# A change to a kernel

A Trainium2 kernel in raw Bass. Each change is traced through the code before it is run; then its result is given, and at the end why.

## The inputs

The reference program's inputs, by name, type and shape:

~~~text
x: float32 [512, 1024]
src: int32 [8192]
dst: int32 [8192]
L0_gnn_W_hh: float32 [2048, 1024]
L0_gnn_b_hh: float32 [1024]
L0_gnn_W_oo: float32 [2048, 1024]
L0_gnn_b_oo: float32 [1024]
L0_gnn_W_ho: float32 [2048, 1024]
L0_gnn_b_ho: float32 [1024]
L0_gnn_W_a: float32 [1024, 1]
L0_gnn_b_a: float32 [1]
L0_gnn_W_hn: float32 [2048, 1024]
L0_gnn_b_hn: float32 [1024]
L0_gnn_W_on: float32 [2048, 1024]
L0_gnn_b_on: float32 [1024]
L1_gnn_W: float32 [1024, 1024]
L1_gnn_b: float32 [1024]
~~~

## The kernel

This version passes the check below. Parts that the changes do not touch are left out, as marked.

~~~python
from contextlib import ExitStack
import concourse.bass as bass
from concourse import mybir
P = 128
FB = 512
ALU = mybir.AluOpType
ACT = mybir.ActivationFunctionType
AX = mybir.AxisListType
F32 = mybir.dt.float32
F32R = mybir.dt.float32r
U16 = mybir.dt.uint16
BF16 = mybir.dt.bfloat16
FP16 = mybir.dt.float16
I32 = mybir.dt.int32
U32 = mybir.dt.uint32
E_HH, E_OO = 256, 1280
# ... lines 17 to 20 left out
def gnn_kernel(nc, x, src, dst, W_hh, b_hh, W_oo, b_oo, W_ho, b_ho, W_a, b_a,
               W_hn, b_hn, W_on, b_on, W1t, b1, out):
    N, D = x.shape
    E = src.shape[0]
    NM = N // P
    KT = D // P
    NN = D // FB
    ET = E // P
    T_HH, T_OO = E_HH // P, E_OO // P
    T_HO = ET - T_HH - T_OO
    EARLY = T_HH + T_OO
    assert NM == 4 and KT == 8 and NN == 2 and N == FB and NH == P
    with ExitStack() as ctx:
        def sem(name):
            return ctx.enter_context(nc.semaphore(name))
# ... lines 36 to 38 left out
        def sb(name, shape, dt, size=None, over=None, shift=0):
            width = mybir.dt.size(dt)
            for n in shape[1:]:
                width *= n
            if over is None:
                off = at.get("end", BASE)
                at["end"] = off + -(-(size or width) // 32) * 32
            else:
                off = at[over] + shift
            at[name] = off
            return nc.alloc_sbuf_tensor_at(name, shape, dt, offset=off)
        actT_h = sb("actT_h", [P, KT, N], F32R)
        actT_l = sb("actT_l", [P, KT, N], F32R)
        hrow = sb("hrow", [P, NM, D], F32)
        at["end"] += 4 * 8 * D
        ring_h = sb("ring_h", [P, KT, FB], F32R)
# ... lines 55 to 62 stand in the diff
        OS = 4
        G, TC = 8, 7
        topsum = sb("topsum", [P, NM, D], F32)
        onehot = sb("onehot", [P, OS, 4, N], BF16, over="topsum")
        stage = sb("stage", [P, 4, FB], F32)
        bias2 = sb("bias2", [P, 2, D], F32)
        wa_b = sb("wa_b", [P, D], F32)
        iota_f = sb("iota_f", [P, N], FP16)
        ident = sb("ident", [P, P], F32)
# ... lines 72 to 77 left out
        base = sb("base", [ET, 1], F32)
# ... lines 79 to 84 left out
        newton = sb("newton", [P, 2, N], F32, over="bias2", shift=4 * D)
        pack_i = {g: sb(f"pack{g}_i", [1, GROUPS[g]], I32) for g in (G, TC)}
# ... lines 87 to 95 stand in the diff
        mv = sb("mv", [P, NM, 2], F32)
# ... lines 97 to 112 left out
        assert at["end"] <= nc.sbuf_usable_end
# ... lines 114 to 120 stand in the diff
                  sb("mask_oo", [P, NM, N], BF16, over="bias2", shift=4 * D),
                  sb("mask_hh", [P, NM, N], BF16, over="bias2")]
# ... lines 123 to 130 stand in the diff
        s_idx = sem("edges_loaded")
        s_const = sem("consts_loaded")
        s_bias = sem("bias_loaded")
        s_raw = [sem(f"raw_loaded{i}") for i in range(RAW)]
        s_high = sem("w_high_ready")
        s_low = sem("w_low_ready")
        s_slot = sem("w_slots_free")
        s_bank = sem("table_banks_done")
        s_copied = sem("table_banks_free")
        s_st = [sem(f"stage_stored{i}") for i in range(4)]
        s_hst = sem("h_parts_stored")
        s_hld = [sem(f"h_parts_loaded{m}") for m in range(NM)]
        s_ht = sem("head_rows_joined")
        s_hn = sem("head_weights_used")
        s_hnc = sem("head_banks_done")
        s_mask = sem("masks_ready")
        s_part = sem("onehot_parts_ready")
# ... lines 148 to 150 left out
        s_rsin = sem("rsqrt_input")
# ... lines 152 to 157 stand in the diff
        s_tl = sem("transposed_low")
        s_idxT = sem("edges_transposed")
        s_spanok = sem("edge_blocks_ready")
        s_idxok = sem("edges_ready")
# ... lines 162 to 165 left out
        s_edge = sem("gather_slots_free")
        s_sum = sem("edge_rows_summed")
        s_oh = sem("onehots_ready")
        s_ohu = sem("onehot_slots_free")
        s_seed = sem("inverse_seeds")
        s_kind = sem("kind_counted")
        s_kfree = sem("kind_banks_free")
# ... lines 173 to 177 left out
        s_hr_h = sem("rows_high")
        s_hr_l = sem("rows_low")
# ... lines 180 to 188 left out
        s_outst = [sem(f"out_stored{i}") for i in range(2 * NM)]
# ... lines 190 to 205 stand in the diff
        TP_ATT = TP_H + NM
        TP_Z = TP_ATT + KT
        @block.sync
# ... lines 209 to 224 stand in the diff
            def load_behind_head(w, row, n, used, k):
                sp.wait_ge(s_hn, used * KT + k + 1)
                sp.dma_start(raw[:, k, :], w[row + k * P:row + (k + 1) * P, n * FB:(n + 1) * FB]).then_inc(s_raw[k], 16)
# ... lines 228 to 250 left out
        def _(pool):
# ... lines 252 to 269 left out
            pool.dma_start(wa_b[:, :], W_a.rearrange("d a -> a d").partition_broadcast(P)).then_inc(s_const, 16)
            pool.dma_start(ba[:, :], b_a.rearrange("(a d) -> a d", a=1).partition_broadcast(P)).then_inc(s_const, 16)
            def bias(place, b):
# ... lines 273 to 278 stand in the diff
                pool.wait_ge(s_hr_l, m + 1)
                pool.dma_start(h_lo[m * P:(m + 1) * P, :], hrow_l[:, m, :]).then_inc(s_hst, 16)
            pool.wait_ge(s_idxok, 1)
# ... lines 282 to 290 left out
            def gather_dst(q, kinds):
                c = USE[q, 1]
                slot_free(c)
                pool.indirect_dma_start(out=gath[:, c % GB, :], out_offset=None, in_=tab_b[0:kinds * N, :],
                                        in_offset=bass.IndirectOffsetOnAxis(ap=tabl_i[:, q, 1:2], axis=0)).then_inc(s_ga[c % GB], 16)
            def gather_add(q, kinds):
                c = USE[q, 0]
                pool.wait_ge(s_ga[c % GB], c // GB * 16 + 16)
                pool.indirect_dma_start(out=gath[:, c % GB, :], out_offset=None, in_=tab_b[0:kinds * N, :],
                                        in_offset=bass.IndirectOffsetOnAxis(ap=tabl_i[:, q, 1:2], axis=0),
                                        compute_op=ALU.add).then_inc(s_g[c % GB], 16)
            def tables_landed(kinds):
# ... lines 303 to 311 stand in the diff
                gather_src(q, 1)
            tables_landed(1)
            pool.wait_ge(s_copied, NM + NM * 4)
            for q in range(FIRST):
                if q in PLAIN:
                    gather_dst(q, 1)
# ... lines 318 to 335 stand in the diff
            pool.wait_ge(s_ohu, OS + 2 * ET)
            bias(0, b_hn)
# ... lines 338 to 343 stand in the diff
            bias(0, b1)
        def chunk_done(eng, q):
            eng.wait_ge(s_slot, KT + q * KT + KT)
        def bank_done(eng, q, m):
            if m < NM - 1:
                eng.wait_ge(s_bank, q * (NM - 1) + m + 1)
            else:
# ... lines 351 to 379 stand in the diff
        @block.scalar
        def _(act):
            for j, e in enumerate((src, dst)):
                rows = e.rearrange("(t p) -> t p", p=P)
                to = 0
# ... lines 385 to 390 stand in the diff
            root(0)
            def high(dst, b, count):
                act.wait_ge(s_tp, count)
                nc.scalar.copy(dst, ps[:, b, :]).then_inc(s_th, 1)
            def h_high(k):
                act.wait_ge(s_tp, k + 1)
# ... lines 397 to 403 stand in the diff
                nc.scalar.copy(count_d[:, t, :, :], ps[:, 0:NM, :]).then_inc(s_ccopy, 1)
# ... lines 405 to 415 left out
            def store_b(q):
                for m in range(NM):
                    act.wait_ge(s_copied, NM + q * NM + m + 1)
                    act.dma_start(table(q, m), stage[:, m, :]).then_inc(s_st[m], 16)
# ... lines 420 to 448 stand in the diff
                    act.wait_ge(s_seed, (f - 1) * 6 + j + 1)
                    if f == 1:
                        nc.scalar.activation(place, place, ACT.Ln, bias=ones[:, :]).then_inc(s_seed, 1)
# ... lines 452 to 457 stand in the diff
                        rounds(q * KT + k + AHEAD, q * KT + k + AHEAD + 1)
                    if q == 0 and k >= 4:
                        m = k - 4
                        act.wait_ge(s_norm, m + 1)
                        nc.scalar.activation(hrow_h[:, m, :], hrow[:, m, :], ACT.Relu).then_inc(s_hr_h, 1)
# ... lines 463 to 475 stand in the diff
                    if (q, k) == (LAST_COUNTS, 7):
                        counts(1)
                        counts(2)
# ... lines 479 to 484 left out
                h_high(k)
# ... lines 486 to 492 stand in the diff
            nc.scalar.activation(rs_root[:, :], rs_root[:, :], ACT.Exp, scale=-0.5).then_inc(s_dseed, 1)
# ... lines 494 to 533 left out
        def _(pe):
# ... lines 535 to 537 left out
            def codes(g, size):
                return nc.values_load_multi_w_load_instructions(
                    pack_i[size][0:1, bass.ds(g, 1)], engines=[mybir.EngineType.PE], min_val=0, max_val=8 ** size - 1,
                    skip_runtime_bounds_check_because="the codes are packed on the chip, 3 bits each")[1][0]
# ... lines 542 to 556 left out
            def open_masked(t):
                pe.wait_ge(s_mask, t + 1)
                for b in range(NM):
                    nc.tensor.matmul(ps[:, b, :], ident_b[:, :], mask_b[t][:, b, :], start=True, stop=False, skip_group_check=True)
# ... lines 561 to 574 left out
            def chunk(q, first, ms, bank_free=None, before=None, after=None, counted=False):
                for k in range(KT):
                    if before:
                        before(k)
                    pe.wait_ge(s_low, RAW + q * KT + k + 1)
                    for m in ms:
                        if k == 0 and bank_free:
                            bank_free(m)
                        for i, (w, v) in enumerate(passes(actT_h[:, k, m * P:(m + 1) * P], actT_l[:, k, m * P:(m + 1) * P],
                                                          ring_h[:, k, :], ring_l[:, k, :])):
                            mm = nc.tensor.matmul(ps[:, first + m, :], w, v, start=(k == 0 and i == 0),
                                                  stop=(k == KT - 1 and i == 2))
                        if counted and k == KT - 1 and m < NM - 1:
                            mm.then_inc(s_bank, 1)
                    mm.then_inc(s_slot, 1)
                    if after:
                        after(k)
            def edge_chunk(q, before=None, after=None):
                chunk(q, NM, range(NM), lambda m: pe.wait_ge(s_copied, q * NM + m + 1), before, after, counted=True)
# ... lines 594 to 601 left out
            def last_counts(k):
                for j in range(2):
# ... lines 604 to 611 left out
                    pe.wait_ge(s_oh, q + 1)
                    accumulate(reg[0], t % G, t % OS, 1)
# ... lines 614 to 654 stand in the diff
                        mm = nc.tensor.matmul(ps[:, bank, m:m + 1], adj[:, k, m * P:(m + 1) * P], vector(k), start=(k == 0), stop=(k == NM - 1))
# ... lines 656 to 678 stand in the diff
                    pe.wait_ge(s_dinv, 1)
                    pe.wait_ge(s_copied, base + 5)
                    adj_columns(6, lambda k: dinv[:, k:k + 1])
                pe.wait_ge(s_att, m + 1)
                for k in range(NM):
                    mm = nc.tensor.transpose(ps[:, k, m * P:(m + 1) * P], logit_d[:, 0, m, k * P:(k + 1) * P], ident[:, :])
# ... lines 685 to 744 left out
        def _(dve):
# ... lines 746 to 749 left out
            def step(ins):
                chain[0] += 1
# ... lines 752 to 757 stand in the diff
                nc.vector.tensor_scalar(onehot[:, s, 1, :], iota_f[:, :], node_f[:, q, 2:3], None, ALU.is_equal).then_inc(s_oh, 1)
# ... lines 759 to 788 left out
            def h_low(k):
                dve.wait_ge(s_th, k + 1)
# ... lines 791 to 797 stand in the diff
# ... lines 798 to 802 left out
            sums = [0]
            def edge(q):
                c = USE[q, 0]
                if q in PLAIN:
                    d = USE[q, 1]
                    dve.wait_ge(s_ga[c % GB], c // GB * 16 + 16)
                    dve.wait_ge(s_ga[d % GB], d // GB * 16 + 16)
                    nc.vector.tensor_tensor(gath[:, c % GB, :], gath[:, c % GB, :], gath[:, d % GB, :], ALU.add).then_inc(s_sum, 1)
                    sums[0] += 1
                    dve.wait_ge(s_sum, sums[0])
                else:
# ... lines 814 to 834 stand in the diff
                                                    op0=ALU.max, op1=ALU.mult))
                step(nc.vector.scalar_tensor_tensor(out=logit_d[:, t, c, :], in0=newton[:, :, :], scalar=2.0, in1=logit_d[:, t, c, :],
                                                    op0=ALU.subtract, op1=ALU.mult))
            def make_mask(t):
# ... lines 839 to 845 stand in the diff
                                                   accum_out=mx3[:, t, k:k + 1]).then_inc(s_kfree, 1)
# ... lines 847 to 867 left out
            nc.vector.tensor_scalar(rows_f[:, 2, :], rows_f[:, 1, :], base[:, 0:1], None, ALU.subtract).then_inc(s_idxT, 1)
            for k in range(KT // 2, KT):
# ... lines 870 to 875 stand in the diff
# ... lines 876 to 878 left out
                step(nc.vector.tensor_reduce(pack_f[:, 0:n], code_w[:, 0:g * n].rearrange("p (n t) -> p n t", t=g), AX.X, ALU.add))
                step(nc.vector.tensor_copy(pack_i[g][:, :], pack_f[:, 0:n]))
# ... lines 881 to 895 stand in the diff
                    step(nc.vector.tensor_tensor(adj[:, c, :], adj[:, c, :] if stage_ else count_d[:, 0, c, :], count_d[:, stage_ + 1, c, :], ALU.add))
                else:
                    for k in (2 * half, 2 * half + 1):
                        ins = nc.vector.scalar_tensor_tensor(out=adj[:, k, :], in0=iota_f[:, :], scalar=rowid[:, k:k + 1],
# ... lines 900 to 917 stand in the diff
                    if (q, k) in INVERSE_AT:
# ... lines 919 to 942 stand in the diff
            nc.vector.tensor_scalar(nmx[:, :], mx[:, :], -1.0, None, ALU.mult).then_inc(s_mx, 1)
            q = CH_EDGE + 2
# ... lines 945 to 971 left out
# ... lines 972 to 978 stand in the diff
                if c == 3 and m < NM - 1:
                    dve.wait_ge(s_updbank, ms.index(m) + 1)
# ... lines 981 to 1010 left out
            for k in range(KT):
# ... lines 1012 to 1018 stand in the diff
                            nc.vector.tensor_tensor(top(m, n), top(m, n), bias2[:, 1, n * FB:(n + 1) * FB], ALU.add).then_inc(s_top, 1)
# ... lines 1020 to 1084 left out
~~~

## The check

Each version is built for the chip and then run in the instruction-level simulator with its race detector on. The run must end, and the outputs must be finite and agree with the reference within bounds. A version can fail by a data race, a semaphore race, a deadlock, NaN or inf, wrong values, a read of memory that it has not written, or a refusal by the build. The simulator fills memory that was never written with NaN and refuses most reads of bytes that still belong to an earlier tile.

## Change 1, to the kernel above

~~~diff
--- before.py
+++ after.py
@@ -55,8 +55,8 @@
         ring_l = sb("ring_l", [P, KT, FB], F32R)
         RAW = 8
         raw = sb("raw", [P, RAW, FB], F32)
-        GB = 10
-        gath = sb("gath", [P, GB, D], F32, over="hrow", shift=8 * D)
+        GB = 8
+        gath = sb("gath", [P, GB, D], F32, over="hrow", shift=16 * D)
         rows = sb("rows", [P, NM, D], F32, over="hrow", shift=16 * D)
         logit_d = sb("logit_d", [P, 3, NM, N], F32)
         count_d = sb("count_d", [P, 3, NM, N], U16)
@@ -87,9 +87,10 @@
         node_f = sb("node_f", [P, ET, 3], F32)
         tabl_f = sb("tabl_f", [P, ET, 2], F32, over="logit_d", shift=20 * P)
         tabl_i = sb("tabl_i", [P, ET, 2], U32)
+        hh_i = sb("hh_i", [P, 2 * T_HH], I32)
+        lgh = sb("lgh", [P, T_HH, NN], F32)
         lg = sb("lg", [P, ET], F32)
         lgr = sb("lgr", [P, ET], F32)
-        lgp = sb("lgp", [P, 3, ET], BF16)
         lgs = sb("lgs", [P, 3, ET], F32)
         ba = sb("ba", [P, 1], F32)
         stats = sb("stats", [P, NM, 2, 6], F32)
@@ -114,7 +115,11 @@
         adj = sb("adj", [P, NM, N], F32, over="hrow")
         hrow_l = sb("hrow_l", [P, NM, D], F32R, over="rows")
         hrow_h = sb("hrow_h", [P, NM, D], F32R, over="rows", shift=4 * NM * D)
-        hT = sb("hT", [P, KT, P], F32, over="wa_b")
+        hT = sb("hT", [P, KT, P], F32, over="hrow", shift=8 * D)
+        hh_rows = sb("hh_rows", [P, 2 * T_HH, D], F32, over="topsum")
+        featT = [sb("featT_src", [P, KT, E_HH], F32, over="hrow", shift=8 * D),
+                 sb("featT_dst", [P, KT, E_HH], F32, over="stage")]
+        featT_out = sb("featT_out", [P, KT, E_HH], F32, over="logit_d", shift=4 * NM * N)
         attT_h = sb("attT_h", [P, NM, N], F32R, over="logit_d", shift=4 * NM * N)
         attT_l = sb("attT_l", [P, NM, N], F32R, over="logit_d", shift=8 * NM * N)
         mask_b = [sb("mask_ho", [P, NM, N], BF16, over="logit_d", shift=4 * (2 * NM * N + 2 * N)),
@@ -123,8 +128,10 @@
         adj_h = sb("adj_h", [P, NM, N], F32R, over="logit_d")
         adj_l = sb("adj_l", [P, NM, N], F32R, over="count_d")
         ps = ctx.enter_context(nc.psum_tensor("ps", [P, 8, FB], F32))
-        tab_a = nc.dram_tensor("tab_a", [3 * N, D], F32).ap()
-        tab_b = nc.dram_tensor("tab_b", [3 * N, D], F32).ap()
+        tab_a = nc.dram_tensor("tab_a", [2 * N, D], F32).ap()
+        tab_b = nc.dram_tensor("tab_b", [2 * N, D], F32).ap()
+        h_rows = nc.dram_tensor("h_rows", [N, D], F32).ap()
+        hh_dst = nc.dram_tensor("hh_dst", [P, KT * E_HH], F32).ap()
         h_hi = nc.dram_tensor("h_hi", [N, D], F32R).ap()
         h_lo = nc.dram_tensor("h_lo", [N, D], F32R).ap()
         s_x = [sem(f"x_loaded{m}") for m in range(NM)]
@@ -152,6 +159,14 @@
         s_degin = sem("degrees_copied")
         s_dseed = sem("degree_seeds")
         s_root = sem("square_roots")
+        s_hd = sem("h_stored")
+        s_hidx = sem("hh_edges_loaded")
+        s_hg = [sem(f"hh_rows_gathered{i}") for i in range(2 * T_HH)]
+        s_ftp = sem("hh_transposed_banks")
+        s_ft = sem("hh_features_ready")
+        s_fst = sem("hh_dst_stored")
+        s_fld = sem("hh_dst_loaded")
+        s_hhd = sem("hh_banks_read")
         s_norm = sem("h_normed")
         s_tp = sem("transposed_banks")
         s_th = sem("transposed_high")
@@ -190,16 +205,22 @@
         def passes(hi, lo, mh, ml):
             return ((hi, mh), (hi, ml), (lo, mh))
         block = ctx.enter_context(nc.Block())
-        KINDS = ((W_ho, b_ho), (W_oo, b_oo), (W_hh, b_hh))
-        TILES = (T_HO, T_OO, T_HH)
-        CH_EDGE = 3 * 2 * NN
+        CH_HH = 2 * 2 * NN
+        CH_EDGE = CH_HH + 2 * NN
+        TG = T_HO + T_OO
+        HH = [(half, n) for half in range(2) for n in range(NN)]
+        HH_BANK = ((5, 6), (7, 4))
+        def is_split(q):
+            return not CH_HH <= q < CH_EDGE
+        def nth_split(q):
+            return q if q < CH_HH else q - (CH_EDGE - CH_HH)
         hn, on = (W_hn, (0,)), (W_on, (1, 2, 3))
         NODE = [[(w, r, n, ms) for (w, ms), n in order]
                 for r, order in ((0, ((on, 0), (on, 1))), (D, ((hn, 0), (hn, 1), (on, 0), (on, 1))))]
-        PLAIN = [q for q in range(T_HO + T_OO) if q % 2]
-        USES = [(q, e) for q in range(ET) for e in ((0, 1) if q in PLAIN else (0,))]
+        PLAIN = [q for q in range(TG) if q % 2]
+        USES = [(q, e) for q in range(TG) for e in ((0, 1) if q in PLAIN else (0,))]
         USE = {u: c for c, u in enumerate(USES)}
-        ADDED = {q: sum(1 for p in range(q + 1) if p not in PLAIN and USE[p, 0] % GB == USE[q, 0] % GB) for q in range(ET)}
+        ADDED = {q: sum(1 for p in range(q + 1) if p not in PLAIN and USE[p, 0] % GB == USE[q, 0] % GB) for q in range(TG)}
         def h_bank(k):
             return (NM + k) % KT
         TP_H = KT
@@ -209,16 +230,43 @@
         def _(sp):
             for m in range(NM):
                 sp.dma_start(rows[:, m, :], x[m * P:(m + 1) * P, :]).then_inc(s_x[m], 16)
+            def store_rows():
+                for m in range(NM):
+                    sp.wait_ge(s_norm, m + 1)
+                    sp.dma_start(h_rows[m * P:(m + 1) * P, :], hrow[:, m, :]).then_inc(s_hd, 16)
             def load(w, row, n, q, k):
                 sp.wait_ge(s_low, q * KT + k + 1)
                 sp.dma_start(raw[:, k % RAW, :], w[bass.ds(row + k * P, P), n * FB:(n + 1) * FB]).then_inc(s_raw[k % RAW], 16)
-            for t, (w, _) in enumerate(KINDS):
-                with sp.Fori(0, 2) as half:
-                    for n in range(NN):
-                        for k in range(KT):
-                            load(w, half * D, n, (half * NN + n) + t * 2 * NN, k)
-            q = CH_EDGE
-            for c in NODE[0]:
+            for n in range(NN):
+                for k in range(KT):
+                    load(W_ho, 0, n, n, k)
+                if n == 0:
+                    store_rows()
+            for n in range(NN):
+                for k in range(KT):
+                    load(W_ho, D, n, NN + n, k)
+            with sp.Fori(0, 2) as half:
+                for n in range(NN):
+                    for k in range(KT):
+                        load(W_oo, half * D, n, (half * NN + n) + 2 * NN, k)
+            def load_behind_hh(w, row, n, c, k):
+                sp.wait_ge(s_slot, KT + (CH_HH + c) * KT + k + 1)
+                sp.dma_start(raw[:, k, :], w[row + k * P:row + (k + 1) * P, n * FB:(n + 1) * FB]).then_inc(s_raw[k], 16)
+            for c, (half, n) in enumerate(HH):
+                for k in range(KT):
+                    if (c, k) == (1, 4):
+                        for i in range(4):
+                            sp.wait_ge(s_st[i], 16 * CH_HH)
+                        sp.wait_ge(s_fst, 16)
+                        sp.dma_start(featT[1].rearrange("p a b -> p (a b)"), hh_dst[:, :]).then_inc(s_fld, 16)
+                    if c == 0:
+                        load(W_hh, 0, n, CH_HH, k)
+                    else:
+                        load_behind_hh(W_hh, half * D, n, c - 1, k)
+            for k in range(KT):
+                load_behind_hh(NODE[0][0][0], NODE[0][0][1], NODE[0][0][2], 3, k)
+            q = nth_split(CH_EDGE + 1)
+            for c in NODE[0][1:]:
                 for k in range(KT):
                     load(c[0], c[1], c[2], q, k)
                 q += 1
@@ -273,6 +321,11 @@
                 pool.dma_start(bias2[:, place, :], b.rearrange("(a d) -> a d", a=1).partition_broadcast(P)).then_inc(s_bias, 16)
             bias(0, b_ho)
             bias(1, b_oo)
+            pool.wait_ge(s_hidx, 64)
+            pool.wait_ge(s_hd, 16 * NM)
+            for i in range(2 * T_HH):
+                pool.indirect_dma_start(out=hh_rows[:, i, :], out_offset=None, in_=h_rows[:, :],
+                                        in_offset=bass.IndirectOffsetOnAxis(ap=hh_i[:, i:i + 1], axis=0)).then_inc(s_hg[i], 16)
             for m in range(NM):
                 pool.wait_ge(s_hr_h, m + 1)
                 pool.dma_start(h_hi[m * P:(m + 1) * P, :], hrow_h[:, m, :]).then_inc(s_hst, 16)
@@ -303,9 +356,9 @@
                 for i in range(4):
                     pool.wait_ge(s_st[i], 64 * kinds)
             def kinds_of(q):
-                return 1 if q < T_HO else 2 if q < T_HO + T_OO else 3
-            LAG = 3
-            FIRST = 6
+                return 1 if q < T_HO else 2
+            LAG = 2
+            FIRST = 5
             for i in range(4):
                 pool.wait_ge(s_st[i], 32)
             for q in range(FIRST):
@@ -318,18 +371,19 @@
                 else:
                     gather_add(q, 1)
             bias(0, b_hh)
-            for q in range(FIRST, ET):
-                if q in (T_HO, T_HO + T_OO):
+            pool.wait_ge(s_ft, KT)
+            for q in range(FIRST, TG):
+                if q == T_HO:
                     tables_landed(kinds_of(q))
                 gather_src(q, kinds_of(q))
                 if q in PLAIN:
                     gather_dst(q, kinds_of(q))
                 if q - LAG >= FIRST and q - LAG not in PLAIN:
                     gather_add(q - LAG, kinds_of(q - LAG))
-            for q in range(ET - LAG, ET):
+            for q in range(TG - LAG, TG):
                 if q not in PLAIN:
-                    gather_add(q, 3)
-            pool.wait_ge(s_edge, ET + GB)
+                    gather_add(q, 2)
+            pool.wait_ge(s_edge, TG + GB)
             for m in range(NM):
                 pool.dma_start(hrow_h[:, m, :], h_hi[m * P:(m + 1) * P, :]).then_inc(s_hld[m], 16)
                 pool.dma_start(hrow_l[:, m, :], h_lo[m * P:(m + 1) * P, :]).then_inc(s_hld[m], 16)
@@ -338,6 +392,7 @@
             bias(1, b_on)
             pool.wait_ge(s_deg, 2)
             pool.wait_ge(s_adjs, 2)
+            pool.wait_ge(s_hnc, NN)
             for m in range(NM):
                 pool.dma_start(hrow[:, m, :], x[m * P:(m + 1) * P, :]).then_inc(s_xr[m], 16)
             pool.wait_ge(s_top, 7)
@@ -351,29 +406,34 @@
                 chunk_done(eng, q)
         FIRST_COUNTS = 2
         LAST_COUNTS = FIRST_COUNTS + ET // (2 * KT) - 1
-        SUM_AT = {(6 + i, k): (i * TC + k,) for i in range(6) for k in range(TC)}
-        SUM_AT |= {(12, 0): (42, 43), (12, 1): (44, 45), (12, 2): (46, 47), (12, 3): (48, 49), (12, 4): (50, 51),
-                   (12, 6): (52, 53), (12, 7): (54, 55)}
-        SUM_AT |= {(13, 0): (56,), (13, 1): (57, 58), (13, 2): (59,), (13, 3): (60, 61), (13, 5): (62, 63)}
-        assert [q for at_ in sorted(SUM_AT) for q in SUM_AT[at_]] == list(range(ET))
-        EARLIER = 12
-        EDGE_AT = {divmod(48 + i // TC * KT + i % TC - EARLIER, KT): i for i in range(42)}
-        EDGE_AT |= {divmod(84 + i, KT): 42 + i for i in range(22)}
-        EDGE_AT = {at_: EDGE_AT[at_] for at_ in sorted(EDGE_AT)}
-        assert list(EDGE_AT.values()) == list(range(ET))
+        HH_TILES = (TG, TG + 1)
+        SUM_AT = {(6 + i, k): (i * 7 + k,) for i in range(2) for k in range(7)}
+        SUM_AT |= {(8 + i, k): (14 + i * 5 + j,) for i in range(4) for j, k in enumerate((0, 2, 3, 5, 6))}
+        SUM_AT |= {(12, k): (34 + k,) for k in range(7)}
+        SUM_AT |= {(13, k): (41 + k,) for k in range(6)}
+        SUM_AT |= {(14, 0): (47,), (14, 1): (48,), (14, 2): (49,), (14, 3): (50, 51), (14, 5): HH_TILES, (14, 6): (52, 53),
+                   (14, 7): (54, 55), (15, 0): (56, 57), (15, 1): (58, 59), (15, 2): (60,), (15, 3): (61,)}
+        SUM_AT = {at_: SUM_AT[at_] for at_ in sorted(SUM_AT)}
+        SUMS = [q for qs in SUM_AT.values() for q in qs]
+        assert sorted(SUMS) == list(range(ET))
+        ORDER = {q: i for i, q in enumerate(SUMS)}
+        LAST_OF_KIND = (T_HO - 1, ET - 1, TG - 1)
+        ONEHOT_AT = {}
+        for (c, k), qs in SUM_AT.items():
+            ONEHOT_AT[divmod(c * KT + k - 1, KT)] = qs
+        EDGE_AT = {divmod(4 * KT + 4 + i // 7 * KT + i % 7, KT): (i,) for i in range(24)}
+        EDGE_AT |= {divmod(8 * KT + 2 * i, KT): (24 + i,) for i in range(16)}
+        EDGE_AT |= {(11, 7): (40,)}
+        EDGE_AT |= {divmod(12 * KT + (3 * i) // 2, KT): (41 + i,) for i in range(10)}
+        EDGE_AT |= {(14, 0): (51,), (14, 1): (52,), (14, 2): (53,), (14, 3): (54,), (14, 5): (55,), (14, 6): (56,), (14, 7): (57,),
+                    (15, 0): (58, 59), (15, 1): (60,), (15, 2): (61,)}
+        assert [q for at_ in sorted(EDGE_AT) for q in EDGE_AT[at_]] == list(range(TG))
         ADJ_AT = {(6, 1): (0, 0), (6, 3): (0, 1), (6, 5): (1, 0), (6, 7): (1, 1), (7, 2): (2, 0), (7, 5): (2, 1)}
-        ONEHOT_AT = {divmod(c * KT + k - 1, KT): qs for (c, k), qs in SUM_AT.items() if c < 13 or k < 5}
-        ONEHOT_AT |= {(12, 4): (52, 53), (13, 3): (62, 63)}
-        del ONEHOT_AT[12, 5]
-        assert [q for at_ in sorted(ONEHOT_AT) for q in ONEHOT_AT[at_]] == list(range(ET))
-        SPLIT_AT = {(5 + i, KT - 1): (i * TC, i * TC + TC) for i in range(6)}
-        SPLIT_AT |= {(11, 7): (42, 52), (12, 4): (52, 56), (12, 6): (56, 59), (13, 1): (59, 62), (13, 3): (62, 64)}
-        SLOT, SLOT_FREE, user = {}, {}, {s: ET - OS + s for s in range(OS)}
-        for q in range(ET):
-            SLOT[q] = q % TC % OS if q < 6 * TC else (q - 6 * TC) % OS
-            SLOT_FREE[q] = OS + user[SLOT[q]] + 1
-            user[SLOT[q]] = ET + q
-        LAST_OF_KIND = (T_HO - 1, T_HO + T_OO - 1, ET - 1)
+        SPLIT_AT = {(5, 7): (0, 7), (6, 7): (7, 14), (7, 7): (14, 19), (8, 7): (19, 24), (9, 7): (24, 29), (10, 7): (29, 34),
+                    (11, 7): (34, 41), (12, 3): (TG, ET), (12, 7): (41, 46), (13, 7): (46, 51), (14, 0): (51, 52), (14, 3): (52, 54),
+                    (14, 5): (54, 56), (14, 7): (56, 58), (15, 0): (58, 60), (15, 1): (60, 61), (15, 2): (61, 62)}
+        KIND_AT = {(14, 4): 0, (14, 6): 2}
+        SLOT = {q: i % OS for q, i in ORDER.items()}
         SEED_AT = dict(zip([divmod(6 * KT + i, KT) for i in range(18)], [(f, j) for f in range(3) for j in range(6)]))
         def is_a(q):
             return q // NN % 2 == 0
@@ -385,6 +445,9 @@
                 for first, n in ((EARLY, T_HO), (T_HH, T_OO), (0, T_HH)):
                     act.dma_start(rows_i[to:to + n, j, :], rows[first:first + n, :]).then_inc(s_idx, 16)
                     to += n
+            for e, end in enumerate((src, dst)):
+                for t in range(T_HH):
+                    act.dma_start(hh_i[:, 2 * t + e:2 * t + e + 1], end[t * P:(t + 1) * P].rearrange("(p a) -> p a", a=1)).then_inc(s_hidx, 16)
             def root(i):
                 act.wait_ge(s_rsin, i + 1)
                 nc.scalar.activation(rs_root[:, :], rs_in[:, :], ACT.Sqrt).then_inc(s_root, 1)
@@ -397,7 +460,7 @@
                 nc.scalar.activation(actT_h[:, k, :], ps[:, h_bank(k), :], ACT.Relu).then_inc(s_th, 1)
             def round_w(q, k):
                 act.wait_ge(s_raw[k], (q if q < CH_EDGE + 2 else q + 2) * 16 + 16)
-                act.wait_ge(s_slot, q * KT + k + 1)
+                act.wait_ge(s_slot, (CH_HH if q == CH_EDGE else q) * KT + k + 1)
                 nc.scalar.copy(ring_h[:, k, :], raw[:, k % RAW, :]).then_inc(s_high, 1)
             def counts(t):
                 act.wait_ge(s_cdone, t + 1)
@@ -420,29 +483,34 @@
             def keep_first_halves():
                 chunk_done(act, CH_EDGE)
                 for i in range(3):
-                    act.wait_ge(s_st[i], 16 * CH_EDGE)
+                    act.wait_ge(s_st[i], 16 * CH_HH)
                     nc.scalar.copy(stage[:, i, :], ps[:, NM + 1 + i, :]).then_inc(s_copied, 1)
-            def keep_second_halves():
-                chunk_done(act, CH_EDGE + 1)
-                act.wait_ge(s_ohu, OS + 2 * ET)
-                for m in range(1, NM):
-                    nc.scalar.copy(topsum[:, m, FB:D], ps[:, NM + m, :]).then_inc(s_copied, 1)
+            def keep_second_halves(ms):
+                for m in ms:
+                    if m == 1:
+                        chunk_done(act, CH_EDGE + 1)
+                        nc.scalar.copy(stage[:, 3, :], ps[:, NM + m, :]).then_inc(s_copied, 1)
+                    else:
+                        nc.scalar.copy(topsum[:, m, FB:D], ps[:, NM + m, :]).then_inc(s_copied, 1)
             def keep_head_rows():
                 for n in range(NN):
                     act.wait_ge(s_hnc, n + 1)
                     nc.scalar.copy(topsum[:, 0, n * FB:(n + 1) * FB], ps[:, NM + n, :]).then_inc(s_copied, 1)
             def logit_parts(q):
-                act.wait_ge(s_oh, ET + q + 1)
+                act.wait_ge(s_oh, ET + ORDER[q] + 1)
                 s = SLOT[q]
                 for i in (1, 2, 0):
                     ins = nc.scalar.mul(onehot[:, s, 1 + i, :], onehot[:, s, 1, :], lgs[:, i, q:q + 1])
                 ins.then_inc(s_part, 1)
             def rounds(p, end):
                 for i in range(p, end):
-                    round_w(i // KT, i % KT)
+                    if is_split(i // KT):
+                        round_w(i // KT, i % KT)
             def seed(f, j):
                 t, h = divmod(j, 2)
                 place = logit_d[:, t, 2 * h:2 * h + 2, :]
+                if (f, t) == (0, 1):
+                    act.wait_ge(s_fst, 16)
                 if f == 0:
                     nc.scalar.activation(place, count_d[:, t, 2 * h:2 * h + 2, :], ACT.Relu, bias=minus[:, :]).then_inc(s_seed, 1)
                 else:
@@ -452,6 +520,14 @@
                     else:
                         nc.scalar.activation(place, place, ACT.Exp, scale=-1.0).then_inc(s_seed, 1)
             AHEAD = 2
+            HH_AT = {3: (0, 1), 5: (2, 3), 6: (4, 5), 7: (6, 7)}
+            def hh_features(j):
+                if j == 0:
+                    act.wait_ge(s_hr_l, NM)
+                    act.wait_ge(s_hd, 16 * NM)
+                act.wait_ge(s_ftp, j + 1)
+                place = featT[0][:, 2 * j:2 * j + 2, :] if j < 4 else featT_out[:, 2 * j - KT:2 * j - KT + 2, :]
+                nc.scalar.activation(place.rearrange("p a b -> p (a b)"), ps[:, 2 + j % 2, :], ACT.Relu).then_inc(s_ft, 1)
             def edge_chunk(q):
                 for k in range(KT):
                     if q * KT + k + AHEAD < (CH_EDGE + 2) * KT:
@@ -463,13 +539,19 @@
                     if k == 1 and q:
                         if q > CH_EDGE:
                             keep_first_halves()
-                        elif is_a(q - 1):
+                        elif q <= CH_HH and is_a(q - 1):
                             copy_a(q - 1)
+                    if q == 1 and k in HH_AT:
+                        for j in HH_AT[k]:
+                            hh_features(j)
+                        if k == KT - 1:
+                            act.wait_ge(s_ft, KT)
+                            act.dma_start(hh_dst[:, :], featT_out.rearrange("p a b -> p (a b)")).then_inc(s_fst, 16)
                     for t in SUM_AT.get((q, k), ()):
                         logit_parts(t)
                     if (q, k) in SEED_AT:
                         seed(*SEED_AT[q, k])
-                    if k == 3 and 0 < q <= CH_EDGE and not is_a(q - 1):
+                    if k == 3 and 0 < q <= CH_HH and not is_a(q - 1):
                         store_b(q - 1)
                     if (q, k) == (LAST_COUNTS, 3):
                         counts(0)
@@ -486,7 +568,13 @@
             for q in range(CH_EDGE + 2):
                 edge_chunk(q)
             q = CH_EDGE + 2
-            keep_second_halves()
+            keep_second_halves((1,))
+            for at_ in SUM_AT:
+                if at_[0] >= q:
+                    for t in SUM_AT[at_]:
+                        logit_parts(t)
+            act.wait_ge(s_ohu, OS + 2 * ET)
+            keep_second_halves((2, 3))
             act.wait_ge(s_degin, 1)
             nc.scalar.activation(rs_root[:, :], rs_in[:, :], ACT.Ln).then_inc(s_dseed, 1)
             act.wait_ge(s_dseed, 1)
@@ -614,41 +702,64 @@
                     if q + 1 in (T_HO, T_HO + T_OO, ET):
                         close_banks(s_cdone)
             def add_logits(q, place, s):
-                pe.wait_ge(s_part, q + 1)
+                pe.wait_ge(s_part, ORDER[q] + 1)
                 accumulate(reg[0], place, s, 3)
-            def uniform_sums(i, k):
-                if k == 0:
-                    reg[0] = codes(i, TC)
-                if k < TC:
-                    add_logits(i * TC + k, k, k % OS)
-            def last_sums(c, k):
+            def sums(c, k):
                 for q in SUM_AT.get((c, k), ()):
-                    if q in (T_HO, T_HO + T_OO):
-                        t = 1 if q == T_HO else 2
-                        pe.wait_ge(s_kfree, NM * t)
-                        open_masked(t)
-                    if q % TC == 0 or q in (T_HO, T_HO + T_OO):
+                    if q in (TG, T_HO):
+                        pe.wait_ge(s_kfree, NM if q == TG else 2 * NM)
+                        open_masked(2 if q == TG else 1)
+                    if q % TC == 0 or q in (TG, T_HO):
                         reg[0] = codes(q // TC, TC)
                     add_logits(q, q % TC, SLOT[q])
                     if q in LAST_OF_KIND:
                         close_banks(s_kind)
+            def hh_transposes(k):
+                for j in HH_AT.get(k, ()):
+                    if j == 0:
+                        for i in range(2 * T_HH):
+                            pe.wait_ge(s_hg[i], 16)
+                    if j >= 2:
+                        pe.wait_ge(s_ft, j - 1)
+                    for f in (2 * j, 2 * j + 1):
+                        for t in range(T_HH):
+                            c = f % 2 * E_HH + t * P
+                            mm = nc.tensor.transpose(ps[:, 2 + j % 2, c:c + P], hh_rows[:, 2 * t + f // KT, f % KT * P:(f % KT + 1) * P], ident[:, :])
+                    mm.then_inc(s_ftp, 1)
+            HH_AT = {2: (0, 1), 4: (2, 3), 5: (4, 5), 7: (6, 7)}
+            def hh_chunk(c):
+                half, n = HH[c]
+                for k in range(KT):
+                    sums(CH_HH + c, k)
+                    pe.wait_ge(s_raw[k], (CH_HH + c) * 16 + 16)
+                    if half and k == 0:
+                        pe.wait_ge(s_fld, 16)
+                    for t in range(T_HH):
+                        b = HH_BANK[n][t]
+                        if half == 0 and k == 0:
+                            pe.wait_ge(s_copied, NM * CH_HH + b - NM + 1)
+                        mm = nc.tensor.matmul(ps[:, b, :], featT[half][:, k, t * P:(t + 1) * P], raw[:, k, :],
+                                              start=(half == 0 and k == 0), stop=(half == 1 and k == KT - 1))
+                    mm.then_inc(s_slot, 1)
             edge_chunk(0, before=lambda k: pe.wait_ge(s_tl, max(k + 1, NM)))
             pe.wait_ge(s_idxT, 1)
             for j in range(3):
                 nc.tensor.transpose(ps[:, 0, j * ET:(j + 1) * ET], rows_f[:, j, :], ident[0:ET, 0:ET])
             nc.tensor.transpose(ps[0:1, 1, 0:ET], code[:, :], ident[0:ET, 0:ET]).then_inc(s_idxT, 1)
-            edge_chunk(1)
+            edge_chunk(1, before=hh_transposes)
             pe.wait_ge(s_spanok, 1)
+            pe.wait_ge(s_ft, KT)
             open_banks()
             with pe.Fori(0, 3) as c:
                 edge_chunk(c + FIRST_COUNTS, after=lambda k: count_tiles(c * 2, k))
             edge_chunk(LAST_COUNTS, after=last_counts)
             pe.wait_ge(s_ccopy, 3)
             open_masked(0)
-            with pe.Fori(0, 6) as i:
-                edge_chunk(i + 6, before=lambda k: uniform_sums(i, k))
-            q = CH_EDGE
-            base = NM + NM * CH_EDGE
+            for q in (6, 7):
+                edge_chunk(q, before=lambda k: sums(q, k))
+            for c in range(4):
+                hh_chunk(c)
+            base = NM + NM * CH_HH
             def adj_columns(bank, vector):
                 for m in range(NM):
                     for k in range(NM):
@@ -656,23 +767,36 @@
                 mm.then_inc(s_deg, 1)
             for c, (_, _, _, ms) in enumerate(NODE[0]):
                 def before(k):
-                    last_sums(q + c, k)
+                    sums(CH_EDGE + c, k)
                     if (c, k) == (0, 5):
                         pe.wait_ge(s_adj, 1)
-                        pe.wait_ge(s_copied, NM * CH_EDGE + 1)
+                        pe.wait_ge(s_hhd, 4)
                         adj_columns(4, lambda k: ones[:, :])
-                chunk(q + c, NM, ms, lambda m: pe.wait_ge(s_copied, base + m if c else NM * CH_EDGE + 1 + m), before=before)
-            q += 2
-            pe.wait_ge(s_ht, 1)
-            pe.wait_ge(s_degin, 1)
-            for n in range(NN):
-                if n:
+                def bank_free(m):
+                    if c:
+                        pe.wait_ge(s_copied, base + m)
+                    else:
+                        pe.wait_ge(s_hhd, 2 if m < NM - 1 else 3)
+                chunk(nth_split(CH_EDGE + c), NM, ms, bank_free, before=before)
+            def head_rows(n):
+                if n == 0:
+                    pe.wait_ge(s_ht, 1)
+                    pe.wait_ge(s_degin, 1)
+                else:
                     pe.wait_ge(s_copied, base + 4)
                 for k in range(KT):
                     pe.wait_ge(s_raw[k], (CH_EDGE + 2 + n) * 16 + 16)
                     nc.tensor.matmul(ps[:, NM + n, :], hT[:, k, :], raw[:, k, :], start=(k == 0), stop=(k == KT - 1)).then_inc(s_hn, 1)
                 pe.wait_ge(s_hn, n * KT + KT)
                 pe.sem_inc(s_hnc, 1)
+            for k in range(4):
+                sums(14, k)
+            head_rows(0)
+            for c in (14, 15):
+                for k in range(4 if c == 14 else 0, KT):
+                    sums(c, k)
+            head_rows(1)
+            q = nth_split(CH_EDGE + 2)
             pe.wait_ge(s_kfree, 3 * NM)
             for m in range(NM):
                 if m == NM - 1:
@@ -752,6 +876,8 @@
                 ins.then_inc(s_v, 1)
                 dve.wait_ge(s_v, chain[0])
             f32 = lambda ap: ap.bitcast(F32)
+            bits = lambda ap: ap.bitcast(U32)
+            TOP_BITS = 0xFFFF0000
             def count_onehots(q, s):
                 dve.wait_ge(s_ohu, q + 1)
                 nc.vector.tensor_scalar(onehot[:, s, 0, :], iota_f[:, :], node_f[:, q, 0:1], None, ALU.is_equal)
@@ -791,7 +917,7 @@
                 nc.vector.scalar_tensor_tensor(out=actT_l[:, k, :], in0=ps[:, h_bank(k), :], scalar=0.0, in1=f32(actT_h[:, k, :]),
                                                op0=ALU.max, op1=ALU.subtract).then_inc(s_tl, 1)
             def low_w(q, k):
-                dve.wait_ge(s_high, q * KT + k + 1)
+                dve.wait_ge(s_high, nth_split(q) * KT + k + 1)
                 nc.vector.tensor_tensor(ring_l[:, k, :], raw[:, k % RAW, :], f32(ring_h[:, k, :]), ALU.subtract).then_inc(s_low, 1)
             def copy_b(q):
                 dve.wait_ge(s_bias, 32 if q < 8 else 48)
@@ -814,21 +940,33 @@
                     dve.wait_ge(s_g[c % GB], ADDED[q] * 16)
                 nc.vector.scalar_tensor_tensor(out=gath[:, c % GB, :], in0=gath[:, c % GB, :], scalar=0.0, in1=wa_b[:, :],
                                                op0=ALU.max, op1=ALU.mult, accum_out=lg[:, q:q + 1]).then_inc(s_edge, 1)
+            def hh_edges(n):
+                chunk_done(dve, CH_HH + 2 + n)
+                dve.wait_ge(s_bias, 48)
+                for t in range(T_HH):
+                    b = HH_BANK[n][t]
+                    c = slice(n * FB, (n + 1) * FB)
+                    step(nc.vector.tensor_tensor(ps[:, b, :], ps[:, b, :], bias2[:, 0, c], ALU.add))
+                    nc.vector.scalar_tensor_tensor(out=ps[:, b, :], in0=ps[:, b, :], scalar=0.0, in1=wa_b[:, c],
+                                                   op0=ALU.max, op1=ALU.mult, accum_out=lgh[:, t, n:n + 1]).then_inc(s_hhd, 1)
             def split_logits(a, b):
-                dve.wait_ge(s_edge, GB + b)
+                if a == TG:
+                    dve.wait_ge(s_hhd, 4)
+                    step(nc.vector.tensor_tensor(lg[:, a:b], lgh[:, :, 0], lgh[:, :, 1], ALU.add))
+                else:
+                    dve.wait_ge(s_edge, GB + b)
                 step(nc.vector.tensor_scalar(lgr[:, a:b], lg[:, a:b], ba[:, 0:1], None, ALU.add))
-                for i in range(3):
-                    step(nc.vector.tensor_copy(lgp[:, i, a:b], lgr[:, a:b]))
-                    if i < 2:
-                        step(nc.vector.tensor_tensor(lgr[:, a:b], lgr[:, a:b], lgp[:, i, a:b], ALU.subtract))
-                step(nc.vector.tensor_copy(lgs[:, :, a:b], lgp[:, :, a:b]))
+                step(nc.vector.tensor_scalar(bits(lgs[:, 0, a:b]), bits(lgr[:, a:b]), TOP_BITS, None, ALU.bitwise_and))
+                step(nc.vector.tensor_tensor(lgr[:, a:b], lgr[:, a:b], lgs[:, 0, a:b], ALU.subtract))
+                step(nc.vector.tensor_scalar(bits(lgs[:, 1, a:b]), bits(lgr[:, a:b]), TOP_BITS, None, ALU.bitwise_and))
+                step(nc.vector.tensor_tensor(lgs[:, 2, a:b], lgr[:, a:b], lgs[:, 1, a:b], ALU.subtract))
             def logit_onehots(q):
-                dve.wait_ge(s_ohu, SLOT_FREE[q])
+                dve.wait_ge(s_ohu, ET + ORDER[q] + 1)
                 for j, e in ((0, 0), (1, 2)):
                     ins = nc.vector.tensor_scalar(onehot[:, SLOT[q], j, :], iota_f[:, :], node_f[:, q, e:e + 1], None, ALU.is_equal)
                 ins.then_inc(s_oh, 1)
             def inverse_counts(t, h):
-                dve.wait_ge(s_copied, NM + 8 * NM)
+                dve.wait_ge(s_copied, NM + CH_HH * NM)
                 dve.wait_ge(s_seed, 12 + t * 2 + h + 1)
                 c = slice(2 * h, 2 * h + 2)
                 step(nc.vector.scalar_tensor_tensor(out=newton[:, :, :], in0=count_d[:, t, c, :], scalar=1.0, in1=logit_d[:, t, c, :],
@@ -839,7 +977,7 @@
                 dve.wait_ge(s_ccopy, t + 1)
                 nc.vector.tensor_scalar(mask_b[t][:, :, :], count_d[:, t, :, :], 0.0, -BIG, ALU.is_equal, ALU.mult).then_inc(s_mask, 1)
             def copy_kind(t):
-                dve.wait_ge(s_kind, t + 1)
+                dve.wait_ge(s_kind, (1, 3, 2)[t])
                 for k in range(NM):
                     nc.vector.tensor_tensor_reduce(out=logit_d[:, t, k, :], in0=ps[:, k, :], in1=logit_d[:, t, k, :],
                                                    scale=-1.0, scalar=-BIG, op0=ALU.mult, op1=ALU.max,
@@ -870,6 +1008,9 @@
                 low_w(0, k)
             for k in range(KT // 2):
                 low_w(1, k)
+                dve.wait_ge(s_hr_h, k + 1)
+                nc.vector.scalar_tensor_tensor(out=hrow_l[:, k, :], in0=hrow[:, k, :], scalar=0.0, in1=f32(hrow_h[:, k, :]),
+                                               op0=ALU.max, op1=ALU.subtract).then_inc(s_hr_l, 1)
             dve.wait_ge(s_idxT, 2)
             step(nc.vector.tensor_copy(code_row[:, 0:ET], ps[0:1, 1, 0:ET]))
             for g, n in GROUPS.items():
@@ -881,15 +1022,11 @@
             nc.vector.tensor_copy(node_f[:, :, :].rearrange("p t j -> p j t"),
                                   ps[:, 0, 0:3 * ET].rearrange("p (j t) -> p j t", j=3)).then_inc(s_spanok, 1)
             dve.wait_ge(s_spanok, 1)
-            for a, b, t in ((0, T_HO, 0), (T_HO, T_HO + T_OO, 1), (T_HO + T_OO, ET, 2)):
+            for a, b, t in ((0, T_HO, 0), (T_HO, TG, 1)):
                 step(nc.vector.tensor_scalar(tabl_f[:, a:b, :], node_f[:, a:b, 0:2], float(t * N), None, ALU.add))
-            nc.vector.tensor_copy(tabl_i[:, :, :], tabl_f[:, :, :]).then_inc(s_idxok, 1)
+            nc.vector.tensor_copy(tabl_i[:, 0:TG, :], tabl_f[:, 0:TG, :]).then_inc(s_idxok, 1)
             for k in range(KT // 2, KT):
                 low_w(1, k)
-                m = k - KT // 2
-                dve.wait_ge(s_hr_h, m + 1)
-                nc.vector.scalar_tensor_tensor(out=hrow_l[:, m, :], in0=hrow[:, m, :], scalar=0.0, in1=f32(hrow_h[:, m, :]),
-                                               op0=ALU.max, op1=ALU.subtract).then_inc(s_hr_l, 1)
             def adj_part(stage_, half):
                 c = slice(2 * half, 2 * half + 2)
                 if stage_ < 2:
@@ -900,18 +1037,21 @@
                                                              in1=adj[:, k, :], op0=ALU.is_equal, op1=ALU.add)
                     if half:
                         ins.then_inc(s_adj, 1)
-            MASK_AT = {(LAST_COUNTS, 6): 0, (11, 5): 1, (12, 5): 2}
+            MASK_AT = {(LAST_COUNTS, 6): 0, (11, 5): 1, (12, 2): 2}
             INVERSE_AT = dict(zip([(c, k) for c in range(8, 11) for k in (2, 6)],
                                   [(t, h) for t in range(3) for h in range(2)]))
             dve.wait_ge(s_const, 32)
             low_w(2, 0)
-            for q in range(2, CH_EDGE + 2):
+            dve.wait_ge(s_ftp, KT)
+            for q in range(2, CH_EDGE + 4):
                 for k in range(KT):
                     q1, k1 = divmod(q * KT + k + 1, KT)
-                    if q1 < CH_EDGE + 2:
+                    if q1 < CH_EDGE + 2 and is_split(q1):
                         low_w(q1, k1)
-                    if k == (0 if q <= LAST_COUNTS else 1) and q <= CH_EDGE and not is_a(q - 1):
+                    if k == (0 if q <= LAST_COUNTS or q == CH_HH else 1) and q <= CH_HH and not is_a(q - 1):
                         copy_b(q - 1)
+                    if (q, k) in ((CH_HH + 3, 0), (CH_EDGE, 0)):
+                        hh_edges(0 if q < CH_EDGE else 1)
                     if q <= LAST_COUNTS:
                         for t in (2 * k, 2 * k + 1):
                             count_onehots((q - FIRST_COUNTS) * 2 * KT + t, t % OS)
@@ -919,24 +1059,22 @@
                         inverse_counts(*INVERSE_AT[q, k])
                     if (q, k) in MASK_AT:
                         make_mask(MASK_AT[q, k])
-                    if (q, k) == (12, 5):
-                        copy_kind(0)
-                    if (q, k) in EDGE_AT:
-                        edge(EDGE_AT[q, k])
+                    if (q, k) in KIND_AT:
+                        copy_kind(KIND_AT[q, k])
+                    for p in EDGE_AT.get((q, k), ()):
+                        edge(p)
                     if (q, k) in ADJ_AT:
                         adj_part(*ADJ_AT[q, k])
                     if (q, k) in SPLIT_AT:
                         split_logits(*SPLIT_AT[q, k])
                     for t in ONEHOT_AT.get((q, k), ()):
                         logit_onehots(t)
+                    if (q, k) == (12, 4):
+                        nc.vector.tensor_tensor(hT[:, :, :], f32(actT_h[:, :, 0:P]), f32(actT_l[:, :, 0:P]), ALU.add).then_inc(s_ht, 1)
                     if (q, k) == (12, 7):
                         dve.wait_ge(s_deg, 1)
                         nc.vector.tensor_copy(rs_in[:, :], ps[:, 4, 0:NM]).then_inc(s_degin, 1)
-                    if (q, k) == (13, 4):
-                        copy_kind(1)
-                        dve.wait_ge(s_edge, ET + GB)
-                        nc.vector.tensor_tensor(hT[:, :, :], f32(actT_h[:, :, 0:P]), f32(actT_l[:, :, 0:P]), ALU.add).then_inc(s_ht, 1)
-            copy_kind(2)
+            copy_kind(1)
             dve.wait_ge(s_kfree, 3 * NM)
             step(nc.vector.tensor_tensor(mx[:, :], mx3[:, 0, :], mx3[:, 1, :], ALU.max))
             step(nc.vector.tensor_tensor(mx[:, :], mx[:, :], mx3[:, 2, :], ALU.max))
@@ -972,7 +1110,9 @@
             for k in range(4, KT):
                 low_w(q, k)
             def top(m, n):
-                return topsum[:, m, n * FB:(n + 1) * FB] if m == 0 or n else stage[:, m - 1, :]
+                if m == 0 or m > 1 and n:
+                    return topsum[:, m, n * FB:(n + 1) * FB]
+                return stage[:, 3 if n else m - 1, :]
             def update_row(c, m):
                 n, ms = NODE[1][c][2:]
                 h = slice(n * FB, (n + 1) * FB)
@@ -1012,7 +1152,7 @@
                 low_w(q + 2, k)
                 if k == 4:
                     dve.wait_ge(s_bias, 16 * 5)
-                    dve.wait_ge(s_copied, NM + NM * CH_EDGE + 8)
+                    dve.wait_ge(s_copied, NM + NM * CH_HH + 8)
                     nc.vector.tensor_tensor(topsum[:, 0, :], topsum[:, 0, :], bias2[:, 0, :], ALU.add).then_inc(s_top, 1)
                     for n in range(NN):
                         for m in range(1, NM):
~~~

### Trace

1. The diff, in order.
   - `GB` goes 10→8 and `gath` moves to shift 16D. `hh_i` and `lgh` are added; `lgp` goes.
   - `hT` moves to hrow+8D. `hh_rows` goes over topsum, `featT` over hrow+8D and stage, `featT_out` over logit_d+8192.
   - The DRAM tables shrink to two kinds; `h_rows` and `hh_dst` are added, with eight semaphore groups.
   - `CH_HH`, `TG`, `HH_BANK` and `nth_split` are new.
   - SP stores h rows, reloads featT[1] and feeds raw to the HH chunks. Pool gathers hh rows; `LAG` is 2, `FIRST` is 5.
   - New tables: `SUM_AT`, `ONEHOT_AT`, `EDGE_AT`, `SPLIT_AT`, `KIND_AT`, `SLOT`.
   - ACT gains `hh_features`. PE gains `hh_transposes` (banks 2,3), `hh_chunk` (banks 5,6,7,4), `sums` and `head_rows`.
   - DVE gains `hh_edges`, a bit-mask split, and reordered kinds, masks and hT. `top` and `keep_second_halves` move one half row to stage[:,3].

2. Overlays. hrow is 0..16D, rows/hrow_l 16D..32D, hrow_h 32D..48D, gath 16D..48D. featT[0] is 8·256·4 = 8192 B, so 8D..16D, the upper half of hrow. Can ACT write it while hrow is still read? `hh_features(0)` waits `s_hr_l, NM` and `s_hd, 16 * NM`, so both the DVE reads and the stores are over. The later hT write at (12,4) comes after `chunk_done(dve, CH_HH + 2)` at (11,0), which is after chunks 8 and 9 read featT[0]. The x reload into hrow waits `s_hnc, NN`. These are ordered.

3. hh_rows occupies topsum, as onehot does. The first count onehot comes after `dve.wait_ge(s_ftp, KT)`, the eighth increment, so every transpose has read hh_rows. Bank reuse: j=2 waits s_ft≥1, j=7 waits s_ft≥6; each matches the reader of j−2. The h transposes in banks 2 and 3 were consumed through `s_tl` ≥ 8 by chunk 0, k=7.

4. raw and the split counts. Chunk 8 loads wait s_low ≥ 64+k+1, which is chunk 7's low_w k, since s_low starts 8 ahead. Chunk 9, k=0 waits s_slot ≥ 8+64+1, the last matmul of HH chunk 8's k=0. Chunk 12 waits on HH chunk 11 and its s_raw target is 13·16. `round_w(12,k)` waits s_slot ≥ 64+k+1, the last ring user, chunk 7. PE asks s_low ≥ 8+64+k+1 for it and DVE asks s_high ≥ 64+k+1. The counts agree.

5. featT[1] over stage: SP waits every s_st at 128, eight stores each, and s_fst, before loading. Could this block? The last store is ACT's at (8,3); HH chunk 0 needs only loads issued before that SP wait, so no cycle. stage is rewritten by `keep_first_halves` after chunk 12, behind the HH reads.

6. HH banks: for b=5, n=0, PE waits s_copied ≥ 32+2, chunk 7's m=1 copy. `hh_edges` increments s_hhd for banks 5,6 and then 7,4; chunk 12 waits 2 for m=1,2 and 3 for m=3, and `adj_columns(4,...)` waits 4. mask_hh overwrites bias2[:,0] at (12,2), after DVE's last bias read at (12,0), which `step` waits out. Its PSUM operands are VectorE's, with one PSUM tensor input per instruction.

7. Gather slots, GB=8: q0..q4 take c=0..6. q5 takes 7 and 8; 8 reuses slot 0 after edge 0, whose add is already issued. q8 takes 12, slot 4, after edge 3. q13 takes 20, slot 4, after q8, added at q10. The exact `slot_free` lines are left out; the order itself has no cycle.

8. Sum order and slots. ORDER runs 0..51, 62, 63, 52..61. Codes reload at 62 (group 8), 63 (group 9), 52 (group 7) and 56. Kinds close at 51, 63, 61, and `copy_kind` waits 1, 2 and 3 for t=0, 2, 1. The onehot slot wait ET+ORDER+1 names the user four places earlier. These agree.

9. Does each tile's split precede its onehot and `logit_parts`? ACT reads `lgs[:, i, q:q + 1]` having waited only `act.wait_ge(s_oh, ET + ORDER[q] + 1)`, so the split must stand before the onehot in DVE order.
   - (6,0): tile 0, onehot at (5,7), split (0,7) there first. It holds.
   - (8..11): tiles 14–18, 19–23, 24–28, 29–33 against splits ending 19, 24, 29, 34. They hold.
   - (12,k), k<7: tiles 34–40 against (34,41) at (11,7). It holds.
   - (13,k): `(13, k): (41 + k,) for k in range(6)` gives tiles 41, 42, 43, 44, 45, 46 at k=0..5.
   - The splits are `(12, 7): (41, 46)`, end exclusive, so 41–45, and `(13, 7): (46, 51)`.
   Tile 46 is summed at (13,5), its onehot is at (13,4), and its split is only at (13,7).

10. Does anything else hold ACT back? Edge 46 falls at 96+15//2 = 103 = (12,7), so the value lg[46] exists but is not split. After (13,4) DVE raises s_oh; ACT at (13,5) runs `rounds` for (13,7) and then `logit_parts(46)`. DVE at (13,6) needs `low_w(13,7)`, which waits for that very round's s_high. So DVE must still do that low_w and five `step` instructions, while ACT's muls follow the round at once. ACT therefore reads lgs column 46 first.

11. Has column 46 been written earlier under that name? `lgs` is its own tile, written only in `split_logits`, each column once; 46 belongs to no earlier range. The read meets never-written bytes, NaN in this simulator. The DVE write at (13,7) is also unordered with it: DVE's only ACT wait there is on the round, which precedes the muls. That is a WAR race as well, seen when the write comes.

12. Remaining stages: 47–50 split at (13,7), onehots from there on; 51 split (14,0), onehot (14,2); 52,53 split (14,3), onehot (14,5); 54,55 at (14,5) and (14,6); 56,57 at (14,7) for both; 58,59 at (15,0); 60 and 61 in step. HH 62,63 split at (12,3), onehot (14,4). Only tile 46 is out of place. The split's operands stay in SBUF, with raw-bit AND as the Trainium skill describes for bit-vector mode.

13. Forecast: ACT's scale operand for tile 46 is expected to be read before any write of it. The never-written read comes first; the unordered later DVE write is the other face of the same fault. No second fault was found.

Verdict before the run: it reads memory that it has not written, or goes out of bounds (chance of passing: 4 in 100).

### Result

The version read memory that it had not written, or went out of bounds.

~~~text
RuntimeError: Attempt to read data for sbuf tensor lgs_88 (id: 45) accessed memory that's uninitialized
~~~

## Trying a fix

Steps 9 to 11 found it. The message names lgs_88, the tile `lgs`: column 46 is used by `logit_parts(46)` at (13,5), behind the onehot of (13,4), while `(13, 7): (46, 51)` splits it later. Moving 46 into the split at (12,7) suffices, after edge 46.

~~~diff
--- before.py
+++ after.py
@@ -431,5 +431,5 @@
         ADJ_AT = {(6, 1): (0, 0), (6, 3): (0, 1), (6, 5): (1, 0), (6, 7): (1, 1), (7, 2): (2, 0), (7, 5): (2, 1)}
         SPLIT_AT = {(5, 7): (0, 7), (6, 7): (7, 14), (7, 7): (14, 19), (8, 7): (19, 24), (9, 7): (24, 29), (10, 7): (29, 34),
-                    (11, 7): (34, 41), (12, 3): (TG, ET), (12, 7): (41, 46), (13, 7): (46, 51), (14, 0): (51, 52), (14, 3): (52, 54),
+                    (11, 7): (34, 41), (12, 3): (TG, ET), (12, 7): (41, 47), (13, 7): (47, 51), (14, 0): (51, 52), (14, 3): (52, 54),
                     (14, 5): (54, 56), (14, 7): (56, 58), (15, 0): (58, 60), (15, 1): (60, 61), (15, 2): (61, 62)}
         KIND_AT = {(14, 4): 0, (14, 6): 2}
~~~

The DVE loop runs `edge(46)` before the split of (12,7), so the wait for GB + 47 is met by its own earlier work, and `lgs` column 46 stands before the onehot that releases ACT. Tiles 47 to 50 keep their split at (13,7), ahead of the onehot of 47. No space or semaphore total changes. What remains is a second fault in the unrun end, around the head rows, the reordered kinds or left-out lines. Chance of passing: 83 in 100.

The patched version passed the check.

The run confirms that column 46 of `lgs` is now written before it is read, and that no second fault stops the check; the patched version was not run on a chip. The patch cures the fault: the bounds 41, 47 and 51 still cover each tile once, and no wait or overlap is given up. A separate entry `(13, 3): (46, 47)`, with (13,7) starting at 47, would also put the split before the one-hots.

## Why change 1 failed

The deciding rule comes from the code: `s_oh` covers `lgs` only if DVE runs `split_logits` for a tile before that tile's one-hots. The `step` waits in the split then finish the write before `s_oh` rises. The kernel before the change kept this order: it split tiles 42–51 at (11,7) and built tile 46's one-hots at (12,1). A chip could give wrong values too: nothing makes ACT wait for the split, so it could scale by whatever bytes lay there.

The trace in hindsight. Step 9 decided it by setting each sum's tiles against the exclusive ends of `SPLIT_AT`; steps 10 and 11 gave the order and the missing earlier write. The unordered later DVE write that step 11 named is gone from the patched version. Step 7 rested partly on the left-out `slot_free` lines. The repair changes only where column 46 is split, so the overlays and the split-chunk counts stand in the patched version unchanged; that clears them in the simulator, not on a chip.

To carry over. When a change rewrites schedule tables, check for each tile that the step producing its data has finished before the step whose semaphore releases the reader, or that the reader waits for that data by another semaphore, taking range ends as exclusive; the asserts on these tables check only tile coverage or order within a table.
